# A change to a kernel

A Trainium2 kernel in raw Bass. Each change is traced through the code before it is run; then its result is given, and at the end why.

## The inputs

From the reference program:

~~~python
kernel_name = 'mk_flamingo_gated_d4_seqx_r4_c39a11'
~~~

The reference program's inputs, by name, type and shape:

~~~text
x: float32 [2, 1024, 256]
ctx_1024: float32 [2, 77, 256]
g_xattn: float32 [4]
g_ffn: float32 [4]
L0_ffn_w_gate: float32 [704, 256]
L0_ffn_w_up: float32 [704, 256]
L0_ffn_w_down: float32 [256, 704]
L1_xattn_Wq: float32 [256, 256]
L1_xattn_bq: float32 [256]
L1_xattn_Wk: float32 [256, 256]
L1_xattn_bk: float32 [256]
L1_xattn_Wv: float32 [256, 256]
L1_xattn_bv: float32 [256]
L1_xattn_We: float32 [256, 256]
L1_xattn_be: float32 [256]
L1_ffn_W1: float32 [256, 1024]
L1_ffn_b1: float32 [1024]
L1_ffn_W2: float32 [1024, 256]
L1_ffn_b2: float32 [256]
L2_xattn_ln_gamma: float32 [256]
L2_xattn_ln_beta: float32 [256]
L2_xattn_w_q: float32 [256, 1024]
L2_xattn_w_kv: float32 [256, 2048]
L2_xattn_w_out: float32 [1024, 256]
L2_xattn_b_out: float32 [256]
L2_xattn_gate: float32 [1]
L2_ffn_kernel: float32 [256, 256]
L2_ffn_bias: float32 [256]
L2_ffn_a: float32 [256, 16]
L2_ffn_b: float32 [16, 256]
L3_xattn_Wq: float32 [256, 256]
L3_xattn_bq: float32 [256]
L3_xattn_Wk: float32 [256, 256]
L3_xattn_bk: float32 [256]
L3_xattn_Wv: float32 [256, 256]
L3_xattn_bv: float32 [256]
L3_xattn_Wo: float32 [256, 256]
L3_xattn_bo: float32 [256]
L3_ffn_gate_w: float32 [16, 256]
L3_ffn_w_gate: float32 [16, 256, 128]
L3_ffn_w_up: float32 [16, 256, 128]
L3_ffn_w_down: float32 [16, 128, 256]
L3_ffn_sw_gate: float32 [256, 128]
L3_ffn_sw_up: float32 [256, 128]
L3_ffn_sw_down: float32 [128, 256]
~~~

## The kernel

This version passes the check below. Parts that the changes do not touch are left out, as marked.

~~~python
from contextlib import ExitStack
import concourse.bass as bass
from concourse import mybir
from concourse.alu_op_type import AluOpType as ALU
F32 = mybir.dt.float32
F32R = mybir.dt.float32r
BF16 = mybir.dt.bfloat16
I32 = mybir.dt.int32
ACT = mybir.ActivationFunctionType
AX_X = mybir.AxisListType.X
AX_XY = mybir.AxisListType.XY
RMAX = bass.bass_isa.ReduceOp.max
P = 128
D = 256
KD = D // P
B, S = 2, 1024
T = B * S // P
TB = T // B
SK = 77
H = 16
HK = H * SK
KT = -(-HK // P)
EPS = 1e-5
# ... lines 24 to 27 left out
NM1 = 1024 // P
# ... lines 29 to 34 stand in the diff
MAGIC_E2M1 = 1.5 * 2.0 ** 22
NUDGE = 1.0 - 2.0 ** -24
SCORE_BANKS = [(0, 6), (6, 12), (12, 16)]
# ... lines 38 to 40 left out
class Count:
    def __init__(self, sem=None):
        self.sem, self.base, self.k, self.odd = sem, 0, 0, 0
# ... lines 44 to 46 left out
    def up(self):
        self.k += 1
        self.odd ^= 1
        return self.n
def looped(eng, counts, trips, body):
    starts = [c.n for c, _ in counts]
    with eng.Fori(0, trips) as i:
        for (c, per), start in zip(counts, starts):
            c.base, c.k = start + i * per, 0
        body(i)
        for c, per in counts:
            assert c.k == per, (c.k, per)
    for (c, per), start in zip(counts, starts):
        c.base, c.k = start + trips * per, 0
def has(t):
    return not isinstance(t, int) or 0 <= t < T
# ... lines 63 to 76 stand in the diff
    with ExitStack() as stack:
        enter = stack.enter_context
        def sb(name, shape, dt=F32):
            return enter(nc.sbuf_tensor(name, shape, dt))
        def sem(name):
            return enter(nc.semaphore(name))
        x = sb("x", [P, T * D])
        ident = sb("ident", [P, P])
        ones3 = sb("ones3", [96, P], BF16)
# ... lines 86 to 88 left out
        mhalf = sb("mhalf", [P, GT])
        tg = sb("tg", [P, 9])
# ... lines 91 to 97 stand in the diff
        gw_lo = sb("gw_lo", [P, KD, NE], F32R)
        mv = sb("mv", [P, GT, 2])
        st = sb("st", [P, GT, 6])
        ve = sb("ve", [P, GT])
        rstd = sb("rstd", [P, GT])
# ... lines 103 to 106 left out
        EW = KD * EH * 2 + D
        early, early_at = region("early", 13376)
        zone2, zone2_at = region("zone2", (NE + 1) * EW)
        zone13, zone13_at = region("zone13", 10456)
        work, work_at = region("work", 8960)
        def carve(arena, at, shape, dt=F32, rows=P):
            n = 1
            for d in shape:
                n *= d
            words = n if dt != BF16 else (n + 1) // 2
            assert at[0] + words <= arena.shape[1], (at, shape)
            ap = arena[0:rows, at[0]:at[0] + words]
            at[0] += words
            if dt != F32:
                ap = ap.bitcast(dt)
            if len(shape) == 2:
                ap = ap.rearrange("p (a b) -> p a b", a=shape[0])
            elif len(shape) == 3:
                ap = ap.rearrange("p (a b c) -> p a b c", a=shape[0], b=shape[1])
            return ap
        def rounded(name, base, word, shape):
            return nc.alloc_sbuf_tensor_at(name, shape, F32R, offset=base + 4 * word)
        VW = {1: 17, 2: 65, 3: 17}
        A, crow, Vb, Wo = {}, {}, {}, {}
        at = [0]
        A[2] = carve(zone2, at, (KD, B * HK))
        crow[2] = carve(zone2, at, (B * HK,), BF16, 96)
        wo_at = at[0]
        Wo[2] = carve(zone2, at, (8, D))
# ... lines 136 to 154 stand in the diff
        w12_raw = early[:, FP4_END:FP4_END + 4096]
        w12_lo = rounded("w12_lo", early_at, FP4_END, [P, 4096])
        w12_hi = rounded("w12_hi", early_at, KD * B * HK, [P, 4096])
# ... lines 158 to 174 stand in the diff
        wo_hi = rounded("wo_hi", early_at, at[0], [P, 8 * D])
# ... lines 176 to 184 left out
        bank = [enter(nc.psum_tensor(f"bank{n}", [P, 512], F32)) for n in range(8)]
# ... lines 186 to 190 left out
        def end_stage(eng, name):
            eng.drain().then_inc(stage_done, 1)
            nstage[name] = nstage.get(name, 0) + 1
            eng.wait_ge(stage_done, NENG * nstage[name])
        vector_waits_taken = sem("vector_waits_taken")
        tensor_waits_taken = sem("tensor_waits_taken")
# ... lines 197 to 206 stand in the diff
        def link(dve, instruction):
            instruction.then_inc(chain, 1)
            dve.wait_ge(chain, chain_n.up())
        def settle(eng, taken=vector_waits_taken):
            eng.sem_inc(taken, 1)
        def stage_sems(name, *names):
# ... lines 213 to 219 stand in the diff
                             *(("o_ready", "on_ready", "hi_done") if l else ())) for l in range(4)}
        f_s = {0: stage_sems("ffn0", *FRONT, "gu_ready", "silu_done", "h_done", "m_ready", "hq_ready",
# ... lines 222 to 229 left out
        def ln_stats(dve, t, slot, s, twice=False):
            link(dve, dve.bn_stats(st[:, slot, :], xt(t)))
            settle(dve)
            link(dve, dve.bn_aggr(mv[:, slot, :], st[:, slot, :]))
            mul, add = (1.0 + EPS, EPS * EPS) if twice else (1.0, EPS)
            dve.tensor_scalar(ve[:, slot:slot + 1], mv[:, slot, 1:2], mul, add, ALU.mult,
                              ALU.add).then_inc(s["stat_ready"], 1)
# ... lines 237 to 240 left out
        def ln_apply(dve, t, slot, s, dst):
            wait(dve, s["rstd_ready"], t + 1)
            return dve.tensor_scalar(dst, xt(t), mv[:, slot, 0:1], rstd[:, slot:slot + 1], ALU.subtract,
                                     ALU.mult)
        def lead_vector(dve, s, twice=False, apply=True):
# ... lines 246 to 252 left out
        def led(t):
            return isinstance(t, int) and t < 2
        def transposes(pe, s, tr, blocks, banks):
            wait(pe, s["tr_copied"], tr.n - 1)
            dst = bank[banks[tr.odd]]
            at = 0
            for src, rows in blocks:
                n = src.shape[0]
                last = pe.transpose(dst[0:rows, at:at + n], src, ident[0:n, 0:n])
                at += n
            last.then_inc(s["tr_filled"], 1)
            tr.up()
        def take(act, s, tr, dst, rows, cols, banks, shape=None):
            src = bank[banks[tr.odd]][0:rows, 0:cols]
            if shape:
                src = src.rearrange("p (a b) -> p a b", a=shape)
            act.wait_ge(s["tr_filled"], tr.up())
            act.copy(dst, src).then_inc(s["tr_copied"], 1)
        at = [0]
        xn = [carve(work, at, (D,)) for _ in range(2)]
        xnT = [carve(work, at, (KD, P)) for _ in range(2)]
        common = at[0]
        prob = [carve(work, at, (KT * P,)) for _ in range(2)]
# ... lines 276 to 282 stand in the diff
        sg = carve(work, at, (2, FI // 2))
        hy = [carve(work, at, (FI,)) for _ in range(2)]
# ... lines 285 to 291 left out
        at = [2 * D]
# ... lines 293 to 298 left out
        at = [2 * D]
# ... lines 300 to 304 left out
        parts = carve(work, at, (T * P,), BF16, 96)
# ... lines 306 to 311 left out
        WIDTH = {1: 16, 2: 64, 3: 16}
        OUT_BANKS = {1: [(0, 16)], 2: SCORE_BANKS, 3: [(0, 16)]}
        def setup_layout():
            got = {l: {} for l in (1, 2, 3)}
            def put(l, names, slab, at):
                for name in names:
                    n = H * WIDTH[l] // P
                    shape, rows = {"WqT": ((n, D), P), "Wq": ((KD, 1024), P), "Wk": ((KD, n * P), P),
                                   "Wv": ((KD, n * P), P), "KB": ((B, H * SK), P), "kT": ((n, B * SK), P),
                                   "bk": ((n,), P), "qb": ((n,), P), "beta": ((KD,), P), "gsc": ((KD,), P),
                                   "qbB": ((n, 96), P), "bv": ((n * P,), SK), "v": ((B, n * P), SK),
                                   "vp": ((B * KT, WIDTH[l]), P)}[name]
                    got[l][name] = carve(slab, at, shape, F32, rows)
# ... lines 325 to 327 left out
            put(2, ("kT", "vp"), early, at)
            at = [zone2_used]
# ... lines 330 to 346 stand in the diff
            e = WIDTH[l]
            return scratch[l], e, H * e // P, P // e
# ... lines 349 to 370 stand in the diff
            s = set_s
            n0 = before[part, l]
            if part == "kv":
                pe.wait_ge(ld[f"a{l}"], 16 * attn_in[l]["n"])
                nd = n0
                for t in range(nt):
                    wait(pe, s["dve_read"], nd - 3)
# ... lines 378 to 420 left out
        def setup_vector(dve, part, l):
# ... lines 422 to 424 left out
            if part == "kv":
# ... lines 426 to 428 left out
                for t in range(nt):
                    nd += 1
                    dve.wait_ge(s["dve_filled"], nd)
                    src = bank[(nd - 1) % 4][:, 0:B * SK]
# ... lines 433 to 439 stand in the diff
                        kb = dve.tensor_tensor(
                            b["KB"][:, bb, t * hpt * SK:(t + 1) * hpt * SK].rearrange("p (h k) -> p h k", h=hpt),
                            b["kT"][:, t:t + 1, bb * SK:(bb + 1) * SK].to_broadcast([P, hpt, SK]),
                            hmask[e][:, :, None].to_broadcast([P, hpt, SK]), ALU.mult)
                if l == 2:
                    link(dve, kb)
                    nd += 1
# ... lines 447 to 453 stand in the diff
                        nd += 1
                        dve.wait_ge(s["dve_filled"], nd)
                        src = bank[(nd - 1) % 4][0:SK, 0:n]
                        if l == 2:
                            ins = dve.tensor_copy(b["v"][:, bb, c:c + n], src)
                        else:
# ... lines 460 to 466 stand in the diff
                        hi += 1
# ... lines 468 to 470 left out
                        dve.wait_ge(s["hi_done"], hi)
                        dve.scalar_tensor_tensor(r, by_batch(bank[(nd - 1) % 4][0:64, 0:n * B * SK]),
                                                 float(e) ** -0.5, mid, ALU.mult,
                                                 ALU.subtract).then_inc(s["dve_read"], 1)
# ... lines 475 to 480 stand in the diff
            return ap.rearrange("p (b x) -> p b x", b=B)
        def setup_scalar(act, part, l):
            b, e, nt, hpt = setup_buffers(l)
# ... lines 484 to 510 left out
        def setup_pool(pool, l):
            b, e, nt, hpt = setup_buffers(l)
            pool.wait_ge(ld[f"vin{l}"], 16 * 4)
            vb = Vb[l].rearrange("p (b t s e) -> p b t s e", b=B, t=KT, s=3)
            for bb in range(B):
                for j in range(3):
                    pool.tensor_tensor(vb[:, bb, :, j, 0:e], b["vp"][:, bb * KT:(bb + 1) * KT, :],
                                       pmask[:, :, j:j + 1].to_broadcast([P, KT, e]), ALU.mult)
                for c in range(e, VW[l]):
                    last = pool.tensor_tensor(vb[:, bb, :, :, c], pmask[:], pmask[:], ALU.mult)
            last.then_inc(set_s["vb_ready"], 1)
# ... lines 522 to 528 stand in the diff
            sp.wait_ge(ld[f"vout{l}"], 32)
            full = HK // P
            for bb in range(B):
# ... lines 532 to 534 left out
                sp.dma_start(b["vp"][0:HK - full * P, bb * KT + full, :],
                             v_pairs[l][bb * HK + full * P:(bb + 1) * HK, :]).then_inc(ld[f"vin{l}"], 16)
        def load_attention(sp, l):
            b, e, nt, hpt = setup_buffers(l)
            src = attn_in[l]
# ... lines 540 to 546 stand in the diff
                                        apply_absolute_value=True))
# ... lines 548 to 555 left out
        at = [0]
# ... lines 557 to 562 left out
        at = [0]
        k2 = carve(work, at, (KD, D))
        la = carve(work, at, (D,), F32, 16)
# ... lines 566 to 573 stand in the diff
                return raw_gu[n // 2][:, 4 * half:4 * half + 4, :].rearrange("p a b -> p (a b)"), FR, 4 * D
            return raw_d[:, n - 4, :], P, FP
        POOL_PIECES = (0, 2, 4)
        def quantise_vector(dve, pieces):
            s = q_s
            for n in pieces:
                y, rows, cols = fp4_piece(n)
# ... lines 581 to 710 left out
        def bias_scalar(act):
            act.wait_ge(ld["bias"], 16 * 2)
            act.copy(brow[:], braw).then_inc(q_s["bias_hi"], 1)
# ... lines 714 to 722 stand in the diff
            if w == "W12":
                at, width = 2048 + n // 2 * D, D
            elif w == "experts":
                at, width = expert_place(n) * EW, EW
            else:
                width = 8 * D // 4 if w == "Wo" else KD * B * HK // T
# ... lines 729 to 735 stand in the diff
            act.copy(hi, raw).then_inc(w_hi_done, 1)
        def split_pool(pool, w, n):
            raw, hi, lo = weight_parts(w, n)
            pool.wait_ge(w_hi_done, HI_BEFORE[w] + n + 1)
# ... lines 740 to 745 stand in the diff
                if has(t):
                    pe.wait_ge(s["tr_copied"], tr.n)
                    wait(pe, s["exp_done"], t - 1)
# ... lines 749 to 751 left out
                    last.then_inc(s["s_ready"], 1)
# ... lines 753 to 780 left out
        def att0_vector(dve):
            s = a_s[0]
            def step(t, p):
# ... lines 784 to 793 left out
                if has(t - 1):
# ... lines 795 to 798 left out
                    dve.scalar_tensor_tensor(xt(t - 1), y[:, 0:D], small[:, 3:4], xt(t - 1), ALU.mult,
                                             ALU.add).then_inc(s["y_read"], 1)
            pipeline(dve, -2, step, [(chain_n, 8)])
            end_stage(dve, "dve")
        def roots_pool(pool, s, then, behind=None, start=0, pieces=0, between=()):
            first = 2 if between else start // 2 + 1 if behind else 0
            for t in range(2 * first):
                if not led(t):
                    ln_root(pool, t, t % 2, s)
                for w, n in between[t - 1:t] if t else ():
                    split_pool(pool, w, n)
            for w, n in between[2 * first - 1:] if between else ():
                split_pool(pool, w, n)
            with pool.Fori(first, T // 2) as i:
                for p in range(2):
                    ln_root(pool, 2 * i + p, p, s)
                if behind:
                    for p in range(2):
                        split_pool(pool, behind, 2 * i + p - start - 2)
            for n in range(T - start - 2, pieces) if behind else ():
                split_pool(pool, behind, n)
            lead_pool(pool, then)
            end_stage(pool, "pool")
        def three(a, b):
            return (a[0], b[0]), (a[0], b[1]), (a[1], b[0])
# ... lines 824 to 827 left out
        def att_tensor(pe, l):
            s, tr = a_s[l], Count()
            no, nt, vw = len(OUT_BANKS[l]), H * WIDTH[l] // P, VW[l]
            on_units, row = max(1, nt // 4), {1: 0, 2: 2, 3: 4}[l]
            def scores(t, p, j):
# ... lines 833 to 844 stand in the diff
                for k in range(nt):
# ... lines 846 to 850 left out
            def values(t, p, units):
                v0 = ((t - 1) // TB) * KT * 3 * vw
                chunks = 0
                for g, k, a, z in value_items(l):
                    mine = [w[1] for w in value_items(l) if w[0] == g]
                    h0, a0 = OUT_BANKS[l][g][0], tile_heads(k)[0]
                    if k == mine[0]:
                        wait(pe, s["on_ready"], no * (t - 1) + g - 1)
                    if k // 4 == chunks:
                        pe.wait_ge(s["tr_copied"], units[chunks])
                        chunks += 1
                    dst = bank[5 + (g + 1 - p) % 2][:, (a - h0) * vw:(z + 1 - h0) * vw]
                    last = pe.matmul(dst, probT[:, k, :],
                                     Vb[l][:, bass.ds(v0 + (k * 3 + a - a0) * vw, (z - a + 1) * vw)],
                                     start=k == mine[0], stop=k == mine[-1], skip_group_check=True)
# ... lines 866 to 875 stand in the diff
                        n = min(4, nt)
                        pe.wait_ge(s["on_ready"], no * (t - 2) + (1 if no == 1 else 2 + u))
# ... lines 878 to 880 left out
                for j in range(3):
                    if has(t) and j < 2:
                        scores(t, p, j + 1)
                    if has(t - 1):
# ... lines 885 to 888 left out
# ... lines 889 to 904 stand in the diff
            on_units = max(1, H * WIDTH[l] // P // 4)
            def take_high(dst, n):
                src = bank[TR34[tr.odd]][:, 0:n * P].rearrange("p (a b) -> p a b", a=n)
# ... lines 908 to 916 stand in the diff
                elif has(t - 2):
                    take(act, s, tr, onormT, P, 2 * P, TR34, 2)
                if has(t - 1):
                    if has(t - 2) and l == 2:
                        act.wait_ge(s["tr_copied"], tr.n)
# ... lines 922 to 931 stand in the diff
                if l == 3 and (not isinstance(t, int) or 4 <= t < 14):
# ... lines 933 to 939 stand in the diff
            e, no, vw = WIDTH[l], len(OUT_BANKS[l]), VW[l]
            on_units = max(1, H * e // P // 4)
            gate = {1: tg[:, 1:2], 2: tg2[:], 3: tg[:, 3:4]}[l]
            mx, rs = small[:, 32:48], small[:, 48:64]
            def take_low(dst, hi, n):
                src = bank[TR34[tr.odd]][:, 0:n * P].rearrange("p (a b) -> p a b", a=n)
                tr.up()
                dve.wait_ge(s["hi_done"], his.up())
                dve.tensor_tensor(dst, src, hi.bitcast(F32), ALU.subtract).then_inc(s["tr_copied"], 1)
            def step(t, p):
                def shift(j):
                    h0, h1 = SCORE_BANKS[j]
                    n = h1 - h0
                    sc = bank[j][:, 0:n * SK].rearrange("p (h k) -> p h k", h=n)
                    dve.wait_ge(s["s_ready"], 3 * t + j + 1)
                    link(dve, dve.tensor_reduce(mx[:, h0:h1], sc, AX_X, ALU.max))
# ... lines 956 to 963 stand in the diff
                    tr.up()
# ... lines 965 to 967 left out
                for j in range(3 if has(t - 1) else 0):
# ... lines 969 to 987 stand in the diff
                                             ALU.add).then_inc(s["y_read"], 1)
                if has(t - 1):
                    for g, (h0, h1) in enumerate(OUT_BANKS[l]):
                        n = h1 - h0
                        o = bank[5 + (g + 1 - p) % 2][:, 0:n * vw].rearrange("p (h e) -> p h e", h=n)
                        dve.wait_ge(s["o_ready"], no * (t - 1) + g + 1)
                        link(dve, dve.reciprocal(rs[:, h0:h1], o[:, :, e]))
# ... lines 995 to 1001 stand in the diff
        def ffn0_tensor(pe):
            s, tr = f_s[0], Count()
            def step(t, p):
# ... lines 1005 to 1127 left out
        def roots_groups(pool, s, behind, extra=None, then=None):
# ... lines 1129 to 1150 left out
            def up(g, at, m, first=False):
                if first:
                    pe.wait_ge(w_lo_done, LO_BEFORE["W12"] + 2 * m + 1)
                wait(pe, s["relu_done"], NM1 * g + m - 1)
                passes = [(w, a, k) for w, a in ((w12_hi, xg_hi), (w12_hi, xg_lo), (w12_lo, xg_hi))
                          for k in range(KD)]
                for n, (w, a, k) in enumerate(passes):
                    last = pe.matmul(bank[m % 2][:], w[:, k * 1024 + m * P:k * 1024 + (m + 1) * P],
                                     a[:, k, bass.ds(at, 512)], start=n == 0, stop=n == len(passes) - 1)
                last.then_inc(s["h_ready"], 1)
# ... lines 1161 to 1276 left out
        def ffn2_scalar(act):
            s, tr = f_s[2], Count()
            def step(t, p):
# ... lines 1280 to 1287 stand in the diff
            s = f_s[2]
            def step(t, p):
                if isinstance(t, int) and t == T:
                    dve.wait_ge(s["tr_filled"], T)
                    lead_vector(dve, a_s[3])
                if has(t + 1) and not led(t + 2):
                    wait(dve, s["tr_filled"], t)
# ... lines 1295 to 1309 left out
        def weights(part, e, which, k=0):
# ... lines 1311 to 1527 left out
        def _(sp):
            for dst, src in ((ident[:], tables["ident"]), (pmask[:], tables["pmask"]),
                             (hmask[16][:], tables["hmask16"]), (hmask[64][:], tables["hmask64"]),
                             (ctx1[:], ctx_r)):
                sp.dma_start(dst, src).then_inc(ld["const"], 16)
# ... lines 1533 to 1535 left out
            sp.dma_start(small[:, 16:25], gates).then_inc(ld["gate"], 16)
# ... lines 1537 to 1544 stand in the diff
            setup_sync(sp, 2)
            sp.dma_start(raw_d[:, :, 0:FI], fp4_in[2]).then_inc(ld["fp4_down"], 16)
            sp.wait_ge(set_s["act_filled"], before["gate_up"])
            sp.wait_ge(set_s["dve_read"], before["kv", 1])
            sp.wait_ge(set_s["vb_ready"], 2)
# ... lines 1550 to 1565 left out
            sp.dma_start(out.rearrange("(t p) d -> p t d", p=P),
                         x[:].rearrange("p (t d) -> p t d", t=T)).then_inc(ld["x"], 16)
            sp.wait_ge(ld["x"], 32)
        @block.tensor
# ... lines 1570 to 1580 stand in the diff
            end_stage(pe, "pe")
# ... lines 1582 to 1588 left out
            pe.wait_ge(ld["sel"], 16)
# ... lines 1590 to 1601 stand in the diff
            end_stage(act, "act")
# ... lines 1603 to 1609 left out
            moe_scalar(act)
# ... lines 1611 to 1622 stand in the diff
            ffn0_vector(dve)
# ... lines 1624 to 1633 left out
        def _(pool):
# ... lines 1635 to 1640 left out
            for l in (3, 1, 2):
                pool.memset(scratch[l]["vp"][64:128], 0.0).then_inc(set_s["vp_zero"], 1)
            pool.wait_ge(ld["const"], 16 * NCONST)
            setup_pool(pool, 3)
            setup_pool(pool, 2)
            misc_pool(pool)
# ... lines 1647 to 1658 stand in the diff
def kernel(**inputs):
# ... lines 1660 to 1665 left out
    def dram(name, a):
        a = np.ascontiguousarray(a)
        arrays[f"in_{name}"] = a
        return nc.dram_tensor(f"in_{name}", a.shape, mybir.dt.from_np(a.dtype), kind="ExternalInput").ap()
    def by_partition(w):
        return w.reshape(-1, P, w.shape[-1]).transpose(1, 0, 2)
# ... lines 1672 to 1676 left out
    pair = np.arange(KT * P).reshape(KT, P)
    first = np.array([tile_heads(t)[0] for t in range(KT)])
# ... lines 1679 to 1692 left out
# ... lines 1693 to 1699 stand in the diff
        got["n"] = len(got)
        return got
    def rows(v, n):
# ... lines 1703 to 1717 stand in the diff
    fp4_in = [dram("w_gate0", row_tiles(i["L0_ffn_w_gate"], FR)), dram("w_up0", row_tiles(i["L0_ffn_w_up"], FR)),
# ... lines 1719 to 1726 left out
    down = np.concatenate([i["L3_ffn_w_down"], i["L3_ffn_sw_down"][None]]).transpose(1, 0, 2)
    experts = np.concatenate([experts_up(i["L3_ffn_w_gate"], i["L3_ffn_sw_gate"]),
                              experts_up(i["L3_ffn_w_up"], i["L3_ffn_sw_up"]), down], axis=2)
    experts = np.roll(experts, NE + 1 - LAST_SPLIT, axis=1)
# ... lines 1731 to 1739 left out
~~~

## The check

Each version is built for the chip and then run in the instruction-level simulator with its race detector on. The run must end, and the outputs must be finite and agree with the reference within bounds. A version can fail by a data race, a semaphore race, a deadlock, NaN or inf, wrong values, a read of memory that it has not written, or a refusal by the build. The simulator fills memory that was never written with NaN and refuses most reads of bytes that still belong to an earlier tile. The race detector takes semaphore waits and drains, with what follows from them, as order. Queue order serves between TensorE's matmuls and transposes, except in the row-tile case below; on another engine it does not order a compute instruction's write after an earlier compute instruction's read, whatever the distance. It also counts as data races, when nothing orders them, two engines on one PSUM bank and 32-partition quadrant, reads included; two matmuls from different row tiles of one tiling mode into one bank and quadrant; and two Pool instructions in which different Q7 cores both read or both write the same 16 partitions, the cores being counted from each operand's start partition. A wait on an engine's compute instruction covers its earlier compute instructions. Most reads of SBUF or PSUM bytes last written under another tensor's name are refused, padding included.

## Change 1, to the kernel above

~~~diff
--- before.py
+++ after.py
@@ -29,6 +29,7 @@
 NE = 16
 EH = 128
 LAST_SPLIT = 10
+NB = 7
 G = 4
 GT = T // G
 MAGIC_INT = 1.5 * 2.0 ** 23
@@ -63,14 +64,15 @@
 def wait(eng, sem, value):
     if not (isinstance(value, int) and value <= 0):
         eng.wait_ge(sem, value)
-def pipeline(eng, first, step, counts=(), last=T):
+def pipeline(eng, first, step, counts=(), last=T, ahead=2):
+    trips = (T - 4 - ahead) // 2
     for s in range(first, 4):
         step(s, s % 2)
     def pair(i):
         step(2 * i + 4, 0)
         step(2 * i + 5, 1)
-    looped(eng, counts, (T - 6) // 2, pair)
-    for s in range(T - 2, last + 1):
+    looped(eng, counts, trips, pair)
+    for s in range(4 + 2 * trips, last + 1):
         step(s, s % 2)
 def flamingo(nc, x_in, ctx_t, ctx_r, gates, tables, attn_in, bias_rows, fp4_in, ffn1_in, ffn2_in, moe_in,
              v_pairs, out):
@@ -91,7 +93,7 @@
         tg2 = sb("tg2", [P, 1])
         ctxT = sb("ctxT", [P, KD, B * SK])
         ctx1 = sb("ctx1", [SK, B * (D + 1)])
-        brow = sb("brow", [96, 5 * D], BF16)
+        brow = sb("brow", [96, NB * D], BF16)
         gwT = sb("gwT", [P, KD, NE])
         b1c = sb("b1c", [P, NM1])
         gw_hi = sb("gw_hi", [P, KD, NE], F32R)
@@ -136,19 +138,17 @@
         Vb[2] = carve(zone2, at, (B * KT * 3 * VW[2],))
         W2f = carve(zone2, at, (KD, D))
         zone2_used = at[0]
-        at = [0]
-        A[3] = carve(zone13, at, (KD, B * HK))
+        Wq = {}
+        at = [2 * B * HK]
         for l in (1, 3):
-            crow[l] = carve(zone13, at, (B * HK,), BF16, 96)
             Vb[l] = carve(zone13, at, (B * KT * 3 * VW[l],))
             Wo[l] = carve(zone13, at, (2, D))
-        zone13_used = at[0]
-        at = [0]
-        A[1] = carve(early, at, (KD, B * HK))
+            Wq[l] = carve(zone13, at, (KD, D))
+        bv1 = carve(zone13, at, (D,), F32, SK)
+        at = [2 * B * HK]
         wguT = carve(early, at, (KD, 2 * FI))
         wdT = carve(early, at, (FP // P, D))
         FP4_END = at[0]
-        bv1 = sb("bv1", [SK, D])
         QUANT_END = 4 * KD * 4 * D // 2 + 2 * FP + 8 * D + 3 * 64
         W1 = carve(early, at, (KD, 1024))
         W2 = carve(early, at, (NM1, D))
@@ -158,17 +158,11 @@
         a2_raw = zone2[:, 0:KD * B * HK]
         a2_lo = rounded("a2_lo", zone2_at, 0, [P, KD * B * HK])
         a2_hi = rounded("a2_hi", early_at, 0, [P, KD * B * HK])
-        a3_raw = zone13[:, 0:KD * B * HK]
-        a3_lo = rounded("a3_lo", zone13_at, 0, [P, KD * B * HK])
-        a3_hi = rounded("a3_hi", zone2_at, 0, [P, KD * B * HK])
-        a1_raw = early[:, 0:KD * B * HK]
-        a1_lo = rounded("a1_lo", early_at, 0, [P, KD * B * HK])
-        A1_HI_AT = 5888
-        a1_hi = (rounded("a1_hi0", work_at, A1_HI_AT, [P, B * HK]),
-                 rounded("a1_hi1", early_at, KD * B * HK, [P, B * HK]))
-        A_PARTS = {1: ([(a1_hi[0], 0), (a1_hi[1], 0)], [(a1_lo, k * B * HK) for k in range(KD)]),
-                   2: tuple([(a, k * B * HK) for k in range(KD)] for a in (a2_hi, a2_lo)),
-                   3: tuple([(a, k * B * HK) for k in range(KD)] for a in (a3_hi, a3_lo))}
+        kb_raw = {1: early[:, 0:B * HK], 3: zone13[:, 0:B * HK]}
+        kb_lo = {1: rounded("kb_lo1", early_at, 0, [P, B * HK]), 3: rounded("kb_lo3", zone13_at, 0, [P, B * HK])}
+        kb_hi = {1: rounded("kb_hi1", early_at, B * HK, [P, B * HK]),
+                 3: rounded("kb_hi3", zone13_at, B * HK, [P, B * HK])}
+        A2_PARTS = tuple([(a, k * B * HK) for k in range(KD)] for a in (a2_hi, a2_lo))
         wo_raw = zone2[:, wo_at:wo_at + 8 * D]
         wo_lo = rounded("wo_lo", zone2_at, wo_at, [P, 8 * D])
         at = [KD * B * HK]
@@ -197,10 +191,9 @@
         pool_waits_taken = sem("pool_waits_taken")
         w_hi_done = sem("w_hi_done")
         w_lo_done = sem("w_lo_done")
-        HI_BEFORE = {"A1": 0, "W12": 4, "A2": 4 + 16, "Wo": 20 + T, "A3": 24 + T, "experts": 24 + 2 * T}
-        LO_BEFORE = {w: n - 2 for w, n in HI_BEFORE.items()}
+        HI_BEFORE = {"W12": 0, "A2": 16, "Wo": 16 + T, "experts": 20 + T}
+        LO_BEFORE = HI_BEFORE
         pads_zero = sem("pads_zero")
-        a1_lo_by_vector = sem("a1_lo_by_vector")
         chain = sem("vector_chain")
         chain_n = Count(chain)
         pool_chain = sem("pool_chain")
@@ -213,7 +206,7 @@
             return {n: sem(f"{name}_{n}") for n in names}
         FRONT = ("stat_ready", "rstd_ready", "xn_ready", "tr_filled", "tr_copied")
         set_s = stage_sems("setup", "dve_filled", "dve_read", "act_filled", "act_read", "hi_done", "kb_ready",
-                           "vp_zero", "vb_ready")
+                           "kb_hi_done", "kb_lo_done", "vp_zero", "vb_ready")
         q_s = stage_sems("fp4w", "m_ready", "pool_ready", "vector_ready", "misc", "amax", "gw",
                          "tanh", "bias_hi")
         a_s = {l: stage_sems(f"att{l}", *FRONT, "s_ready", "s_read", "exp_done", "y_ready", "y_read",
@@ -276,7 +269,8 @@
         probT = carve(work, at, (KT, P))
         onorm = carve(work, at, (1024,))
         onormT = carve(work, [at[0] - 3 * D], (2, P))
-        assert at[0] <= A1_HI_AT and A1_HI_AT + B * HK <= 8960 - 2 * D
+        qT_hi = [rounded(f"qT_hi{k}", work_at, at[0] + k * D, [P, KD, P]) for k in range(2)]
+        assert at[0] + 2 * D <= 8960 - 2 * D
         xT_hi = [rounded(f"xT_hi{k}", work_at, 2 * D + k * D, [P, KD, P]) for k in range(2)]
         xT_lo = [rounded(f"xT_lo{k}", work_at, 8960 - 2 * D + k * D, [P, KD, P]) for k in range(2)]
         at = [common]
@@ -330,17 +324,17 @@
             put(2, ("qb", "beta", "gsc"), zone2, at)
             put(1, ("kT",), zone2, at)
             at = [0]
-            put(3, ("WqT", "Wk", "Wv", "KB", "kT", "bk", "qb", "qbB", "bv", "v", "vp"), work, at)
-            put(2, ("v",), work, at)
-            assert at[0] <= QUANT_END
+            put(3, ("Wk", "Wv", "kT", "bk", "bv", "v", "vp"), work, at)
+            assert at[0] <= 16 * D
+            put(2, ("v",), work, [16 * D])
             at = [QUANT_END]
-            rest = carve(work, at, (3 * B * SK,), F32, 64)
-            put(1, ("bk", "qb", "qbB", "vp"), work, at)
-            put(1, ("WqT", "Wk", "Wv", "KB"), early, [FP4_END])
+            got[2]["r"] = carve(work, at, (3 * B * SK,), F32, 64)
+            put(1, ("bk", "vp"), work, at)
+            put(1, ("Wk", "Wv"), early, [FP4_END])
             put(1, ("v",), work, [KD * D + 4 * D])
-            got[1]["bv"] = bv1[:]
-            for l in (1, 2, 3):
-                got[l]["r"] = rest
+            got[1]["bv"] = bv1
+            for l in (1, 3):
+                got[l]["KB"] = kb_raw[l].rearrange("p (b x) -> p b x", b=B)
             return got
         scratch = setup_layout()
         def setup_buffers(l):
@@ -349,22 +343,19 @@
         def head_chunks(hpt):
             return [(c, min(c + 3, hpt)) for c in range(0, hpt, 3)]
         before, total = {}, 0
-        for part, l in (("kv", 3), ("bias", 3), ("kv", 2), ("bias", 2), ("kv", 1), ("bias", 1)):
+        after_kv = {}
+        for part, l in (("kv", 3), ("kv", 2), ("bias", 2), ("kv", 1)):
             _, e, nt, hpt = setup_buffers(l)
             before[part, l] = total
             total += nt * len(head_chunks(hpt)) if part == "bias" else nt + (l == 2) + B * -(-H * e // 512)
+            if part == "kv":
+                after_kv[l] = total
         dve_units = total
         before["ab"], dve_units = dve_units, dve_units + 1
-        hi_before = {3: 0, 2: 6, 1: 6 + 8}
-        total = 0
-        for l in (3, 2, "gate_up", 1, "down", "gate_w"):
-            if l in (1, 2, 3):
-                _, e, nt, hpt = setup_buffers(l)
-                before["A", l] = total
-                total += KD * nt * len(head_chunks(hpt))
-            else:
-                before[l] = total
-                total += {"gate_up": 8, "down": 3, "gate_w": 1}[l]
+        _, _, nt2, hpt2 = setup_buffers(2)
+        before["A", 2], before["gate_up"] = 0, KD * nt2 * len(head_chunks(hpt2))
+        before["down"] = before["gate_up"] + 8
+        before["gate_w"] = before["down"] + 3
         KB_ORDER = {3: 1, 2: 2, 1: 3}
         def setup_tensor(pe, part, l):
             b, e, nt, hpt = setup_buffers(l)
@@ -433,7 +424,8 @@
                     if l == 2:
                         ins = dve.tensor_copy(b["kT"][:, t, :], src)
                     else:
-                        ins = dve.tensor_scalar(b["kT"][:, t, :], src, b["bk"][:, t:t + 1], None, ALU.add)
+                        ins = dve.tensor_scalar(b["kT"][:, t, :], src, b["bk"][:, t:t + 1], float(e) ** -0.5,
+                                                ALU.add, ALU.mult)
                     ins.then_inc(s["dve_read"], 1)
                     dve.wait_ge(s["dve_read"], nd)
                     for bb in range(B):
@@ -447,7 +439,9 @@
                     dve.wait_ge(s["dve_filled"], nd)
                     dve.tensor_copy(b["qb"], bank[(nd - 1) % 4][:, 0:nt]).then_inc(s["dve_read"], 1)
                     dve.wait_ge(s["dve_read"], nd)
-                dve.tensor_copy(b["qbB"], b["qb"][:, :, None].to_broadcast([P, nt, 96])).then_inc(s["kb_ready"], 1)
+                    dve.tensor_copy(b["qbB"], b["qb"][:, :, None].to_broadcast([P, nt, 96])).then_inc(s["kb_ready"], 1)
+                else:
+                    kb.then_inc(s["kb_ready"], 1)
                 for bb in range(B):
                     for c in range(0, H * e, 512):
                         n = min(512, H * e)
@@ -460,7 +454,7 @@
                             ins = dve.tensor_tensor(b["v"][:, bb, c:c + n], src, b["bv"][:, c:c + n], ALU.add)
                         ins.then_inc(s["dve_read"], 1)
             if part == "bias":
-                hi = hi_before[l]
+                hi = 0
                 for t in range(nt):
                     for c0, c1 in head_chunks(hpt):
                         nd += 1
@@ -475,6 +469,13 @@
                         dve.wait_ge(s["dve_read"], nd)
                         link(dve, dve.tensor_copy(mid, r))
                         link(dve, dve.tensor_tensor(low, r[0:32], low, ALU.subtract))
+        def key_split_scalar(act, l):
+            act.wait_ge(set_s["kb_ready"], KB_ORDER[l])
+            act.copy(kb_hi[l][:], kb_raw[l]).then_inc(set_s["kb_hi_done"], 1)
+        def key_split_vector(dve, l):
+            dve.wait_ge(set_s["kb_hi_done"], {3: 1, 1: 2}[l])
+            dve.tensor_tensor(kb_lo[l][:], kb_raw[l], kb_hi[l][:].bitcast(F32),
+                              ALU.subtract).then_inc(set_s["kb_lo_done"], 1)
         def crow_view(l, a, z, h0, n):
             return crow[l][a:z].rearrange("p (b x) -> p b x", b=B)[:, :, h0 * SK:(h0 + n) * SK]
         def by_batch(ap):
@@ -522,7 +523,7 @@
         def setup_sync(sp, l):
             b, e, nt, hpt = setup_buffers(l)
             s = set_s
-            sp.wait_ge(s["dve_read"], before["bias", l])
+            sp.wait_ge(s["dve_read"], after_kv[l])
             for bb in range(B):
                 sp.dma_start(v_pairs[l][bb * HK:(bb + 1) * HK, :].rearrange("(h k) e -> k h e", h=H),
                              b["v"][:, bb, :].rearrange("k (h e) -> k h e", h=H)).then_inc(ld[f"vout{l}"], 16)
@@ -540,7 +541,7 @@
             for name, ap in src.items():
                 if name == "n":
                     continue
-                dst = Wo[l] if name == "Wo" else b[name]
+                dst = Wo[l] if name == "Wo" else Wq[l] if name == "Wq" and l != 2 else b[name]
                 sp.dma_start(dst, ap).then_inc(ld[f"a{l}"], 16)
         def fp4_scale(dve, src, sc, inv, apply=True):
             link(dve, dve.tensor_reduce(sc, src.rearrange("p (a b) -> p a b", b=QB), AX_X, ALU.max,
@@ -566,8 +567,8 @@
         lb = carve(work, at, (D,), F32, 16)
         wgr = carve(work, at, (D,), F32, NE)
         wgs = carve(work, at, (D,), F32, NE)
-        braw = carve(work, at, (5 * D,), F32, 96)
-        brest = carve(work, at, (5 * D,), F32, 64)
+        braw = carve(work, at, (NB * D,), F32, 96)
+        brest = carve(work, at, (NB * D,), F32, 64)
         def fp4_piece(n):
             if n < 4:
                 half = n % 2
@@ -714,9 +715,6 @@
         def expert_place(e):
             return e + NE + 1 - LAST_SPLIT if not isinstance(e, int) or e < LAST_SPLIT else e - LAST_SPLIT
         def weight_parts(w, n):
-            if w == "A1":
-                at, c = n % 2 * B * HK + n // 2 * HK, n // 2 * HK
-                return a1_raw[:, at:at + HK], a1_hi[n % 2][:, c:c + HK], a1_lo[:, at:at + HK]
             if w == "W12" and n % 2 == 0:
                 return tuple(a[:, 0:2048].rearrange("p (a b) -> p a b", a=KD)[:, :, n // 2 * P:(n // 2 + 1) * P]
                              for a in (w12_raw, w12_hi, w12_lo))
@@ -729,7 +727,7 @@
                 at = n * width
             return tuple(a[:, bass.ds(at, width)] for a in
                          {"W12": (w12_raw, w12_hi, w12_lo), "A2": (a2_raw, a2_hi, a2_lo),
-                          "A3": (a3_raw, a3_hi, a3_lo), "Wo": (wo_raw, wo_hi, wo_lo),
+                          "Wo": (wo_raw, wo_hi, wo_lo),
                           "experts": (ew_raw, ew_hi, ew_lo)}[w])
         def split_scalar(act, w, n):
             raw, hi, _ = weight_parts(w, n)
@@ -740,6 +738,8 @@
             settle(pool, pool_waits_taken)
             pool.tensor_tensor(lo, raw, hi.bitcast(F32), ALU.subtract).then_inc(w_lo_done, 1)
         TR34 = (3, 4)
+        UNITS = 6
+        AHEAD = {1: 3, 2: 2, 3: 3}
         def att0_tensor(pe):
             s, tr = a_s[0], Count()
             def step(t, p):
@@ -833,12 +833,37 @@
                 h0, h1 = SCORE_BANKS[j]
                 wait(pe, s["s_read"], 3 * t - 2 + j)
                 n, col = (h1 - h0) * SK, (t // TB) * HK + h0 * SK
+                if l != 2:
+                    parts = [(k, max(h0, 8 * k), min(h1, 8 * k + 8)) for k in range(KD)
+                             if max(h0, 8 * k) < min(h1, 8 * k + 8)]
+                    for k, a, z in parts:
+                        for i, (q_, key) in enumerate(three((qT_hi[p], xT_lo[p]), (kb_hi[l], kb_lo[l]))):
+                            last = pe.matmul(bank[j][:, (a - h0) * SK:(z - h0) * SK], q_[:, k, :],
+                                             key[:, bass.ds(col + (a - h0) * SK, (z - a) * SK)],
+                                             start=(k, a, z) == parts[0] and i == 0,
+                                             stop=(k, a, z) == parts[-1] and i == 2, skip_group_check=True)
+                    last.then_inc(s["s_ready"], 1)
+                    return
                 dst = bank[j][:, 0:n]
-                for i, (x_, a) in enumerate(three((xT_hi[p], xT_lo[p]), A_PARTS[l])):
+                for i, (x_, a) in enumerate(three((xT_hi[p], xT_lo[p]), A2_PARTS)):
                     for k in range(KD):
                         pe.matmul(dst, x_[:, k, :], a[k][0][:, bass.ds(col + a[k][1], n)],
                                   start=i == 0 and k == 0, stop=False)
                 pe.matmul(dst, ones3[:], crow[l][:, bass.ds(col, n)], start=False, stop=True).then_inc(s["s_ready"], 1)
+            def queries(p, unit):
+                pe.wait_ge(s["tr_copied"], unit)
+                wait(pe, s["tr_copied"], tr.n - 1)
+                dst = bank[TR34[tr.odd]]
+                for j in range(KD):
+                    out_ = dst[:, j * P:(j + 1) * P]
+                    for k in range(KD):
+                        pe.matmul(out_, Wq[l][:, k, j * P:(j + 1) * P], xnT[p][:, k, :],
+                                  start=j == 0 and k == 0, stop=False, skip_group_check=True)
+                    c = {1: 5, 3: 6}[l] * D + j * P
+                    last = pe.matmul(out_, brow[:, c:c + P], ones3[:], start=False, stop=j == KD - 1,
+                                     skip_group_check=True)
+                last.then_inc(s["tr_filled"], 1)
+                tr.up()
             def project(t, unit):
                 pe.wait_ge(s["tr_copied"], unit)
                 wait(pe, s["y_read"], t - 2)
@@ -866,10 +891,13 @@
                     if k == mine[-1]:
                         last.then_inc(s["o_ready"], 1)
             def step(t, p):
-                if l == 1 and isinstance(t, int) and t in (0, 3):
-                    pe.wait_ge(*((a1_lo_by_vector, 2) if t == 0 else (w_lo_done, 2)))
+                ready = tr.n
+                if l != 2 and has(t + 1):
+                    pe.wait_ge(s["xn_ready"], t + 2)
+                    transposes(pe, s, tr, [(xn[1 - p][:, k * P:(k + 1) * P], P) for k in range(KD)], TR34)
+                    xn_unit = tr.n
                 if has(t):
-                    pe.wait_ge(s["tr_copied"], tr.n)
+                    pe.wait_ge(s["tr_copied"], ready)
                     scores(t, p, 0)
                 if has(t - 2):
                     for u in range(on_units):
@@ -889,16 +917,18 @@
                         transposes(pe, s, tr, [(prob[1 - p][:, k * P:(k + 1) * P], P) for k in range(*PT_CHUNKS[j])],
                                    TR34)
                         units.append(tr.n)
-                if has(t + 1):
+                if l == 2 and has(t + 1):
                     pe.wait_ge(s["xn_ready"], t + 2)
                     transposes(pe, s, tr, [(xn[1 - p][:, k * P:(k + 1) * P], P) for k in range(KD)], TR34)
+                elif has(t + 1):
+                    queries(1 - p, xn_unit)
                 if l == 2 and isinstance(t, int) and t == 2:
                     pe.wait_ge(w_lo_done, LO_BEFORE["Wo"] + 4)
                 if has(t - 2):
                     project(t, on_unit)
                 if has(t - 1):
                     values(t, p, units)
-            pipeline(pe, -1, step, [(tr, 2 * (4 + on_units))], T + 1)
+            pipeline(pe, -1, step, [(tr, 2 * UNITS)], T + 1, AHEAD[l])
             end_stage(pe, "pe")
         def att_scalar(act, l):
             s, tr = a_s[l], Count()
@@ -908,9 +938,8 @@
                 act.wait_ge(s["tr_filled"], tr.up())
                 act.copy(dst, src).then_inc(s["hi_done"], 1)
             def step(t, p):
-                if l == 1 and isinstance(t, int) and t == -1:
-                    for n in range(2):
-                        split_scalar(act, "A1", n)
+                if l != 2 and has(t + 1):
+                    take(act, s, tr, xnT[1 - p], P, D, TR34, KD)
                 if has(t - 2) and l == 2:
                     for u in range(on_units):
                         take_high(onT_hi[:, 4 * u:4 * u + 4, :], 4)
@@ -922,10 +951,10 @@
                     for c0, c1 in PT_CHUNKS:
                         take(act, s, tr, probT[:, c0:c1, :], P, (c1 - c0) * P, TR34, c1 - c0)
                 if has(t + 1):
-                    take_high(xT_hi[1 - p][:], KD)
-                if isinstance(t, int) and t == -1:
-                    for w, n in {1: [("A1", 2), ("A1", 3)], 2: [("Wo", n) for n in range(4)], 3: []}[l]:
-                        split_scalar(act, w, n)
+                    take_high((xT_hi if l == 2 else qT_hi)[1 - p][:], KD)
+                if l == 2 and isinstance(t, int) and t == -1:
+                    for n in range(4):
+                        split_scalar(act, "Wo", n)
                 if has(t):
                     act.wait_ge(s["s_read"], 3 * t + 3)
                     act.activation(prob[p][:, 0:HK], prob[p][:, 0:HK], ACT.Exp).then_inc(s["exp_done"], 1)
@@ -933,7 +962,7 @@
                     split_scalar(act, "experts", t - 4)
             if l == 3:
                 act.wait_ge(ld["moe"], 16)
-            pipeline(act, -1, step, [(tr, 2 * (4 + on_units))], T + 1)
+            pipeline(act, -1, step, [(tr, 2 * UNITS)], T + 1, AHEAD[l])
             end_stage(act, "act")
         def att_vector(dve, l):
             s, tr, his = a_s[l], Count(), Count()
@@ -956,8 +985,11 @@
                     dve.tensor_tensor(prob[p][:, h0 * SK:h1 * SK].rearrange("p (h k) -> p h k", h=n), sc,
                                       mx[:, h0:h1, None].to_broadcast([P, n, SK]),
                                       ALU.subtract).then_inc(s["s_read"], 1)
+                ahead = AHEAD[l]
                 if isinstance(t, int) and t == T + 1:
                     lead_vector(dve, f_s[l])
+                if l != 2 and has(t + 1):
+                    tr.up()
                 if has(t):
                     shift(0)
                 if has(t - 2) and l != 2:
@@ -969,19 +1001,15 @@
                     tr.up()
                 if has(t):
                     shift(1)
-                if has(t + 1) and not led(t + 2):
-                    ln_apply(dve, t + 1, 1 - p, s, xn[1 - p]).then_inc(s["xn_ready"], 1)
+                if has(t + ahead - 1) and not led(t + ahead):
+                    q = (p + ahead - 1) % 2
+                    ln_apply(dve, t + ahead - 1, q, s, xn[q]).then_inc(s["xn_ready"], 1)
                 if has(t):
                     shift(2)
-                if has(t + 2) and not led(t + 2):
-                    ln_stats(dve, t + 2, p, s, twice=l == 2)
-                if l == 1 and isinstance(t, int) and t == -1:
-                    for n in range(2):
-                        raw, hi, lo = weight_parts("A1", n)
-                        dve.wait_ge(w_hi_done, n + 1)
-                        dve.tensor_tensor(lo, raw, hi.bitcast(F32), ALU.subtract).then_inc(a1_lo_by_vector, 1)
+                if has(t + ahead) and not led(t + ahead):
+                    ln_stats(dve, t + ahead, (p + ahead) % 2, s, twice=l == 2)
                 if has(t + 1):
-                    take_low(xT_lo[1 - p][:], xT_hi[1 - p][:], KD)
+                    take_low(xT_lo[1 - p][:], (xT_hi if l == 2 else qT_hi)[1 - p][:], KD)
                 if has(t - 2):
                     dve.wait_ge(s["y_ready"], t - 1)
                     dve.scalar_tensor_tensor(xt(t - 2), bank[7][:, 0:D], gate, xt(t - 2), ALU.mult,
@@ -995,7 +1023,8 @@
                         dve.tensor_tensor(onorm[:, h0 * e:h1 * e].rearrange("p (h e) -> p h e", h=n), o[:, :, 0:e],
                                           rs[:, h0:h1, None].to_broadcast([P, n, e]),
                                           ALU.mult).then_inc(s["on_ready"], 1)
-            pipeline(dve, -2, step, [(tr, 2 * (4 + on_units)), (his, 6 if l == 2 else 2), (chain_n, 2 * (3 + 2 + no))], T + 1)
+            pipeline(dve, -2, step, [(tr, 2 * UNITS), (his, 6 if l == 2 else 2), (chain_n, 2 * (3 + 2 + no))], T + 1,
+                     AHEAD[l])
             end_stage(dve, "dve")
         HALF = FI // 2
         TR45 = (4, 5)
@@ -1280,8 +1309,6 @@
                 if has(t + 1):
                     wait(act, s["y_ready"], t)
                     take(act, s, tr, xnT[1 - p], P, D, TR34, KD)
-                if has(t):
-                    split_scalar(act, "A3", t)
             pipeline(act, -1, step, [(tr, 2)])
             end_stage(act, "act")
         def ffn2_vector(dve):
@@ -1537,8 +1564,7 @@
             sp.dma_start(b1c[:], ffn1_in[2]).then_inc(ld["bias"], 16)
             sp.wait_ge(set_s["vp_zero"], 3)
             setup_sync(sp, 3)
-            sp.wait_ge(set_s["act_filled"], before["A", 2])
-            sp.wait_ge(set_s["dve_read"], before["kv", 2])
+            sp.wait_ge(set_s["dve_read"], after_kv[3])
             sp.wait_ge(set_s["vb_ready"], 1)
             sp.dma_start(raw_gu[0], fp4_in[0]).then_inc(ld["fp4_gate"], 16)
             sp.dma_start(raw_gu[1], fp4_in[1]).then_inc(ld["fp4_up"], 16)
@@ -1570,11 +1596,10 @@
         def _(pe):
             pe.wait_ge(ld["ctx"], 16)
             pe.wait_ge(ld["const"], 16 * NCONST)
-            for part, l in (("kv", 3), ("bias", 3), ("A", 3), ("kv", 2), ("bias", 2), ("A", 2)):
+            for part, l in (("kv", 3), ("kv", 2), ("bias", 2), ("A", 2)):
                 setup_tensor(pe, part, l)
             quantised_tensor(pe, "gate_up")
-            for part in ("kv", "A", "bias"):
-                setup_tensor(pe, part, 1)
+            setup_tensor(pe, "kv", 1)
             quantised_tensor(pe, "down")
             ab_tensor(pe)
             quantised_tensor(pe, "gate_w")
@@ -1590,12 +1615,12 @@
             moe_tensor(pe)
         @block.scalar
         def _(act):
-            for part, l in (("bias", 3), ("A", 3), ("bias", 2), ("A", 2)):
+            key_split_scalar(act, 3)
+            for part, l in (("bias", 2), ("A", 2)):
                 setup_scalar(act, part, l)
             gates_scalar(act)
             quantised_scalar(act, "gate_up")
-            for part in ("A", "bias"):
-                setup_scalar(act, part, 1)
+            key_split_scalar(act, 1)
             quantised_scalar(act, "down")
             bias_scalar(act)
             quantised_scalar(act, "gate_w")
@@ -1611,12 +1636,14 @@
         @block.vector
         def _(dve):
             dve.wait_ge(ld["const"], 16 * NCONST)
-            for part, l in (("kv", 3), ("bias", 3), ("kv", 2), ("bias", 2)):
+            setup_vector(dve, "kv", 3)
+            key_split_vector(dve, 3)
+            for part, l in (("kv", 2), ("bias", 2)):
                 setup_vector(dve, part, l)
             quantise_vector(dve, (0, 1, 2, 3))
             setup_vector(dve, "kv", 1)
             quantise_vector(dve, (4, 5))
-            setup_vector(dve, "bias", 1)
+            key_split_vector(dve, 1)
             misc_vector(dve)
             dve.wait_ge(ld["x"], 16)
             att0_vector(dve)
@@ -1647,12 +1674,12 @@
             roots_pool(pool, a_s[0], f_s[0])
             ffn0_pool(pool)
             zero_pads(pool)
-            roots_pool(pool, a_s[1], f_s[1], between=[("A1", 2), ("A1", 3)])
+            roots_pool(pool, a_s[1], f_s[1])
             roots_groups(pool, f_s[1], {t: [("W12", 2 * t), ("W12", 2 * t + 1)] for t in range(NM1)},
                          then=a_s[2])
             zero_pads(pool)
             roots_pool(pool, a_s[2], f_s[2], between=[("Wo", n) for n in range(4)])
-            roots_pool(pool, f_s[2], a_s[3], "A3", 0, T)
+            roots_pool(pool, f_s[2], a_s[3])
             roots_pool(pool, a_s[3], f_s[3], "experts", 4, LAST_SPLIT)
             roots_groups(pool, f_s[3], {2 * GT - 1: [("experts", n) for n in range(LAST_SPLIT, NE + 1)]},
                          moe_pool_extra(pool))
@@ -1693,7 +1720,7 @@
     def columns(v):
         return v.reshape(-1, P).T
     def attention(l, wq, wk, wv, wo, **more):
-        got = {"WqT": dram(f"WqT{l}", by_partition(wq.T)), "Wk": dram(f"Wk{l}", by_partition(wk)),
+        got = {"Wq": dram(f"Wq{l}", by_partition(wq)), "Wk": dram(f"Wk{l}", by_partition(wk)),
                "Wv": dram(f"Wv{l}", by_partition(wv)), "Wo": dram(f"Wo{l}", by_partition(wo))}
         for name, v in more.items():
             got[name] = dram(f"{name}{l}", v)
@@ -1703,15 +1730,15 @@
         return np.broadcast_to(v, (n, v.shape[0]))
     attn_in = {
         1: attention(1, i["L1_xattn_Wq"], i["L1_xattn_Wk"], i["L1_xattn_Wv"], i["L1_xattn_We"],
-                     qb=columns(i["L1_xattn_bq"]), bk=columns(i["L1_xattn_bk"]), bv=rows(i["L1_xattn_bv"], SK)),
+                     bk=columns(i["L1_xattn_bk"]), bv=rows(i["L1_xattn_bv"], SK)),
         2: attention(2, i["L2_xattn_w_q"], i["L2_xattn_w_kv"][:, :1024], i["L2_xattn_w_kv"][:, 1024:],
-                     i["L2_xattn_w_out"], Wq=by_partition(i["L2_xattn_w_q"]),
+                     i["L2_xattn_w_out"], WqT=by_partition(i["L2_xattn_w_q"].T),
                      beta=columns(i["L2_xattn_ln_beta"]), gsc=columns(i["L2_xattn_ln_gamma"])),
         3: attention(3, i["L3_xattn_Wq"].T, i["L3_xattn_Wk"].T, i["L3_xattn_Wv"].T, i["L3_xattn_Wo"].T,
-                     qb=columns(i["L3_xattn_bq"]), bk=columns(i["L3_xattn_bk"]), bv=rows(i["L3_xattn_bv"], SK)),
+                     bk=columns(i["L3_xattn_bk"]), bv=rows(i["L3_xattn_bv"], SK)),
     }
     biases = np.concatenate([i["L1_xattn_be"], i["L1_ffn_b2"], i["L2_xattn_b_out"], i["L2_ffn_bias"],
-                             i["L3_xattn_bo"]])
+                             i["L3_xattn_bo"], i["L1_xattn_bq"], i["L3_xattn_bq"]])
     bias_rows = dram("bias_rows", rows(biases, 96))
     def row_tiles(w, n):
         return w.reshape(-1, n, w.shape[-1]).transpose(1, 0, 2)
~~~

### Trace

1. Hunks in order, without judgement.
- `NB = 7`; `pipeline` gains `ahead`, so `trips = (T - 4 - ahead) // 2`.
- `brow`, `braw` and `brest` grow from 5D to 7D.
- `zone13` and `early` are re-carved: `A[1]`, `A[3]`, `crow[1]` and `crow[3]` go; `Wq[1]`, `Wq[3]`, `bv1`, `kb_raw`, `kb_hi` and `kb_lo` come.
- `HI_BEFORE`/`LO_BEFORE` are renumbered; `a1_lo_by_vector` goes; `kb_hi_done`, `kb_lo_done` and `qT_hi` come.
- `setup_layout`, `before` and `after_kv` change; `kT` is scaled; `key_split_*` is added; the waits in `setup_sync` change.
- Attention 1 and 3 form queries on the PE (`queries`), with `UNITS = 6` and `AHEAD = 3`.
- `split_scalar(act, "A3", t)` leaves `ffn2_scalar`.
- The setup order on PE, ACT and DVE changes; two `roots_pool` calls lose their split arguments.
- The host sends `Wq` and two more bias vectors.

2. Space. HK = 16*77 = 1232, B*HK = 2464. `zone13`: 4928 + 2*(1020 + 512 + 512) + 256 = 9272 words, under 10456. `kb_raw`/`kb_lo` take words 0-2463 and `kb_hi` takes 2464-4927, below the first `Vb`. The layer-3 block in `work` is 512+512+308+2+256+512+320 = 2422, under 16*D = 4096. These fit.

3. Setup counts. `dve_units`: kv3 is 2+2 = 4, kv2 is 8+1+4 = 13 (17), bias2 is 8 (25), kv1 is 4 (29). So `after_kv` is 4, 17, 29, matching the order kv3, kv2, bias2, kv1 on PE and DVE. `hi = 0` suits a single bias part. `kb_ready` reaches 1, 2, 3 for layers 3, 2, 1, as `KB_ORDER` says. `kb_hi_done` is 1 for layer 3 and 2 for layer 1, as `key_split_vector` expects.

4. Does KB of layer 1, now at `early[:, 0:2464]`, overwrite layer-2 setup data still in use? DVE writes it after a `dve_filled` of kv1. PE reaches that after `("A", 2)` and gate_up in its own program, and the Trainium skill's tensor-engine page says matmuls complete in program order. Where layer 2's `Wq` and `WqT` lie is left out, but any PE reads of them are behind that wait. `vp` of layer 2 is read by Pool, and `sp.wait_ge(set_s["vb_ready"], 2)` precedes the layer-1 section of the sync program. What lies between there and the loads is left out; no conflict is shown.

5. Does `brest` reach live data? If `braw` starts at 1536, `brest` is 3328-5119, past the first 4096 words and perhaps into `raw_d`. ACT runs `bias_scalar` after `quantised_scalar(act, "down")`, so a DVE write after `bias_hi` would be late enough. `misc_vector` is left out, so this stays unproved either way and carries no weight.

6. Transpose units in attention 1 and 3. Per steady step PE makes one transpose of `xn`, one of `onorm` (nt = 2, so `on_units` = 1), three `PT_CHUNKS` and one `queries`: 6. Layer 2 has two, three and one: 6. `2 * UNITS` = 12 fits both. With `ahead` = 3, trips = 4: steps -1 to 3, loop 4 to 11, tail 12 to 17. Nothing is lost.

7. Scores. Bank 1 covers heads 6-12: parts (0, 6, 8) and (1, 8, 12). Only the first matmul has `start`. By the Trainium skill's PSUM page that clears the written bits of the whole bank, so the second part's first matmul overwrites and its later two accumulate. `queries` starts once and then uses disjoint columns. Values are formed correctly: `kT` holds (k + bk) times the scale, and q gets bq through `brow` columns 5D or 6D.

8. Look-ahead on DVE, attention 1. Step -2 does nothing for tiles 0 and 1, since `led(0)` and `led(1)` hold. Step -1: `has(1) and not led(2)` applies tile 1 in slot q = (1+2)%2 = 1 after `rstd_ready` >= 2; then `ln_stats` of tile 2 in slot (1+3)%2 = 0. In a middle step t, tile t+2 goes to `xn[p]`. PE read tile t from there one step earlier, and `s_ready >= 3t+1` in `shift(0)` covers that read. Does tile 2's `ve` write to slot 0 follow Pool's read of tile 0's `ve`? It does if tile 0's only root is the led one, whose `rstd_ready` DVE has waited for. Pool's program therefore decides.

9. Pool, attention 1. The old call had `between=[("A1", 2), ("A1", 3)]`, giving `first = 2`. The static part ran t = 0..3 under `if not led(t): ln_root(...)`, so only 2 and 3 were rooted there, then `Fori(2, 8)` rooted 4..15. That is 14 roots. The new call is `roots_pool(pool, a_s[1], f_s[1])`: `between` is empty and `behind` is None, so `first = 2 if between else start // 2 + 1 if behind else 0` is 0.

10. With `first` = 0 the static part is empty and `pool.Fori(0, 8)` calls `ln_root(pool, 2 * i + p, p, s)` for all 16 tiles. The `led` test is not in that loop, and with a runtime `t` it returns False anyway. Does someone else root tiles 0 and 1? In the version that passes, attention 1 skips them here and `ln_apply` still waits `rstd_ready` `t + 1`. The remaining place is `lead_pool(pool, then)`, called by the previous stage with `then=a_s[1]`, presumably at the end of `ffn0_pool`. Its body is left out, but without those two roots the old counts could never have reached 16. They are therefore rooted twice now.

11. Is `first = 0` harmless because `roots_pool(pool, a_s[0], f_s[0])` uses it too? That is the first stage, with no stage before it to lead its tiles; `att0_vector(dve)` follows directly on the wait for `ld["x"]`. The stages behind it are led: `lead_vector(dve, f_s[l])` ends attention 1 and 2, `lead_vector(dve, a_s[3])` ends ffn2. The same edit hits `roots_pool(pool, f_s[2], a_s[3])`: its old `behind="A3"`, `start=0` gave `first` = 1, which skipped tiles 0 and 1; now it is 0. The last call keeps `"experts", 4`, so `first` = 3 and that stage is sound.

12. Semaphore values in attention 1. The lead raises `stat_ready` to 2 and `rstd_ready` to 2. Pool's extra `ln_root(0)` and `ln_root(1)` find their statistics already signalled, read `ve` slots 0 and 1 again, rewrite `rstd` slots 0 and 1, and take `rstd_ready` to 3 and 4. Meanwhile DVE at step -1 needs only `rstd_ready` >= 2, which the lead supplied. It runs `ln_stats` of tile 2 and writes `ve[:, 0:1]`. Nothing orders that write against Pool's extra read of `ve[:, 0:1]`; the stage barrier lies before both.

13. Next, DVE applies tile 2 at step 0 after `rstd_ready` >= 3. The extra root of tile 0 provides that 3, so the read of `rstd[:, 0:1]` is not ordered after Pool's root of tile 2, whose increment is the fifth. From then on every apply is two roots early. Wrong values could follow too, but the unordered pair comes first and exists on any schedule. No hang follows, since the counts are only too large. All increments of `rstd_ready` come from Pool in its own order, so the fault lies in the bytes and not in the semaphore.

14. Weighing. Layout, counts, scores and query units hold where they are printed. The dropped split arguments also carried the skip of the two led tiles, in attention 1 first and in ffn2 after it. The forecast is a data race between Pool and DVE on `ve` and `rstd` early in attention 1; stale roots would be a consequence. What remains open is the unseen body of `lead_pool`, and the old counts pin that down.

Verdict before the run: it fails with a data race (chance of passing: 5 in 100).

### Result

The version failed with a data race.

~~~text
RaceCondition: Single-core race (core 0)
WRITE(rstd) without proper synchronization with prior op READ(rstd) which is DVE instruction #623, but this WRITE is only synchronized with DVE instructions through #622.
Prior Instruction I-8836 : DVE TensorScalarPtr wait:S[att1_rstd_ready]>=2 out=[dt.float32@work_set+256:[[8960, 128], [1, 256]]] in=[dt.float32@x_set+256:[[4096, 128], [1, 256]], dt.float32@mv_set+2:[[8, 128], [1, 1]], dt.float32@rstd_set+1:[[4, 128], [1, 1]]] op0=AluOpType.subtract reverse0=False op1=AluOpType.mult reverse1=False apply_transpose=False is_tensor_scalar_addr=False is_scalar_tensor_tensor=False is_tensor_tensor_scan=False negate_second_output=False  update:S[att1_xn_ready]++1
Current Instruction I-11551 :  PL TensorTensor wait:S[att1_stat_ready]>=R[Pool_tmp_11548] out=[dt.float32@rstd_set+1:[[4, 128], [1, 1]]] in=[dt.float32@ve_set+1:[[4, 128], [1, 1]], dt.float32@mhalf_set:[[4, 128], [1, 1]]] op=AluOpType.pow  update:S[att1_rstd_ready]++1
~~~

## Trying a fix

Steps 9 to 12 found it. Pool's TensorTensor I-11551 is the extra loop root of tile 1: it writes `rstd` slot 1 (`rstd_set+1`), and nothing orders that write after DVE instruction #623, I-8836, waiting `att1_rstd_ready` >= 2, which reads it. Stages behind a lead need `first` 1. The same early arrival threatens `tr_copied` in `att_tensor`.

~~~diff
--- before.py
+++ after.py
@@ -802,5 +802,5 @@
             end_stage(dve, "dve")
         def roots_pool(pool, s, then, behind=None, start=0, pieces=0, between=()):
-            first = 2 if between else start // 2 + 1 if behind else 0
+            first = 2 if between else 0 if s is a_s[0] else start // 2 + 1
             for t in range(2 * first):
                 if not led(t):
@@ -894,4 +894,5 @@
                 ready = tr.n
                 if l != 2 and has(t + 1):
+                    wait(pe, s["tr_copied"], ready)
                     pe.wait_ge(s["xn_ready"], t + 2)
                     transposes(pe, s, tr, [(xn[1 - p][:, k * P:(k + 1) * P], P) for k in range(KD)], TR34)
~~~

Attention 1 and ffn2 again root tiles 2 to 15 in the loop; attention 0 keeps 0 and attention 3 keeps 3. The added wait stops ACT's copy of the next `xn` unit from standing in for DVE's `take_low` in the count `ready`; DVE reaches that copy without the new transposes, so no deadlock is seen. Later stages have not yet run with this change, so a hidden fault or a wrong value in the left-out lines remains the main risk. Chance of passing: 77 in 100.

The patched version passed the check.

The run passed and bears out the patch to `first`. The extra `tr_copied` wait was not tested alone, so its hunk is not proven by the run; the patched version was not run on a chip. This is a cure. PE gives up issuing the next `xn` transposes before the previous query unit is copied. Two phrases are too broad. "Stages behind a lead need `first` 1": attention 2 and 3 use 2 and 3. "Again root tiles 2 to 15 in the loop": attention 1 formerly rooted 2 and 3 in the static part.

## Why change 1 failed

The race message supplies the rule: a rewrite of a root slot needs an order after DVE's read. Before the change `first` = 2 skipped both led tiles, and the next root of that slot, tile 3, waited for statistics that follow the apply on DVE.

The second fault follows the rule for a wait on a count. An increment it did not count is safe if ordered after the wait or after the counted increments. ACT's copy of the new `xn` unit was ordered after neither DVE's `take_low` increment nor PE's wait for `ready`. Before the change PE took that wait ahead of further transposes.

A chip could be harmed by either fault (not run). The Trainium skill's overview calls unsynchronized access by engines a real hazard. By the code's counts `rstd_ready` runs two ahead, so tile 2 may be applied with a stale root.

The trace in hindsight. Steps 9 to 11 decided it: 14 roots before the change, 16 after, with the lead's two on top. The result supports step 10's inference about `lead_pool`, whose body is left out. Step 12 named `ve` slot 0 as its pair; the message names `rstd` slot 1, which the same step says Pool rewrites.

Step 14's "query units hold where they are printed" is false. PE issues the `xn` transposes before `pe.wait_ge(s["tr_copied"], ready)`, so ACT's `take` of unit `ready` + 1 can meet that wait before DVE has written `xT_lo`. The trace missed this, and no run showed it; the patched version waits before those transposes. The branch is `l != 2`, so attention 3 had the fault too, and step 11's "that stage is sound" holds for its roots only. Step 5 rested on left-out lines, and the patched version leaves that layout unchanged.

To carry over. When a call drops an optional work argument, recompute every loop bound derived from that argument, and check whether the bound also skipped items that an earlier stage already handled and signalled. When an operation moves ahead of a wait on a shared count, check that neither its own increment nor one that it lets another engine make can stand in for one that the wait counts.
